# A change to a kernel

A Trainium2 kernel in raw Bass. Each change is traced through the code before it is run; then its result is given, and at the end why.

## The inputs

The reference program's inputs, by name, type and shape:

~~~text
x: float32 [4, 256, 128]
ctx_1024: float32 [4, 512, 128]
g_xattn: float32 [1]
g_ffn: float32 [1]
L0_xattn_ln_g: float32 [128]
L0_xattn_ln_b: float32 [128]
L0_xattn_cln_g: float32 [128]
L0_xattn_cln_b: float32 [128]
L0_xattn_Wq: float32 [128, 1024]
L0_xattn_Wkv: float32 [128, 128]
L0_xattn_Wo: float32 [1024, 128]
L0_xattn_Wff1: float32 [128, 1024]
L0_xattn_Wff2: float32 [512, 128]
L0_ffn_gate_w: float32 [8, 128]
L0_ffn_correction_bias: float32 [8]
L0_ffn_Wg: float32 [8, 128, 64]
L0_ffn_Wu: float32 [8, 128, 64]
L0_ffn_Wd: float32 [8, 64, 128]
L0_ffn_Wg_s: float32 [128, 64]
L0_ffn_Wu_s: float32 [128, 64]
L0_ffn_Wd_s: float32 [64, 128]
~~~

## The kernel

This version passes the check below. Parts that the changes do not touch are left out, as marked.

~~~python
from contextlib import ExitStack
import concourse.bass as bass
from concourse import mybir
P = 128
F32 = mybir.dt.float32
F16 = mybir.dt.float16
ALU = mybir.AluOpType
ACT = mybir.ActivationFunctionType
AX_X = mybir.AxisListType.X
def flamingo_gated_moe(nc, x, ctx_in, g_xattn, g_ffn, ln_g, ln_b, cln_g, cln_b, Wq, Wkv, Wo, Wff1, Wff2,
                       gate_wT, cbias, Wg, Wu, Wd, Wg_s, Wu_s, Wd_s, out):
    B, N, DIM = x.shape
    J = ctx_in.shape[1]
    INNER = Wq.shape[1]
    DH = Wkv.shape[1] // 2
    H = INNER // DH
    FF = Wff2.shape[0]
    E, _, I = Wg.shape
    NG, TKG, TOPK, ROUTE_SCALE = 4, 2, 4, 2.5
    EPG = E // NG
    assert DIM == P and 2 * DH == P and 2 * I == P and J % P == 0 and N % P == 0
    EPS = 1e-5
    SM_SCALE = DH ** -0.5
    SHIFT = 16.0
    TOK = B * N
    XT = TOK // P
    CT = B * J // P
    IT = N // P
    JT = J // P
    HP = H // 2
    FT = FF // P
    EP = E // 2
    CH = 512
    VW = 2 * DH + 1
    MB = 3
    OW = DH + 1
    UNITS = B * HP
    CHUNKS = 2 * UNITS
    PSLOTS = 6
    LAG = 2
    LEAD = 2
    QLEAD = LEAD + 2
    GP = 1
    GROUPS = HP // GP
    with ExitStack() as stack:
        def sb(name, shape, dt=F32):
            return stack.enter_context(nc.sbuf_tensor(name, shape, dt))
        def sem(name):
            return stack.enter_context(nc.semaphore(name))
        psM = stack.enter_context(nc.psum_tensor("psM", [P, MB, 512], F32))
        psS = stack.enter_context(nc.psum_tensor("psS", [P, 4, 512], F32))
        psO = stack.enter_context(nc.psum_tensor("psO", [P, 512], F32))
        banks = [psM[:, i, :] for i in range(MB)] + [psS[:, i, :] for i in range(4)] + [psO[:, :]]
        xs = sb("xs", [P, XT, DIM])
        yx = sb("yx", [P, XT, DIM])
        cs = sb("cs", [P, CT, DIM])
        stats = sb("stats", [P, XT + CT, 6])
        mv = sb("mv", [P, XT + CT, 2])
        vare = sb("vare", [P, XT + CT])
        std = sb("std", [P, XT + CT])
        rstd = sb("rstd", [P, XT + CT])
        xnT = sb("xnT", [P, 2, TOK], F16)
        xn32 = sb("xn32", [P, N])
        cnT = sb("cnT", [P, B * J])
        wq = sb("wq", [P, 2, INNER], F16)
        wf1 = sb("wf1", [P, 2, 2 * FF], F16)
        wo = sb("wo", [P, 2, HP * DIM], F16)
        wgu = sb("wgu", [P, 2, 2 * E * I], F16)
        wsm = sb("wsm", [P, 2, 2 * I + E], F16)
        wkk = sb("wkk", [P, 2 * DH])
        wv = sb("wv", [P, DH])
# ... lines 72 to 79 left out
        ident = sb("ident", [P, P])
        ident16 = sb("ident16", [P, P], F16)
        lower = sb("lower", [P, E, E])
        esel = sb("esel", [2 * E, EP, 2, I], F16)
        qa = sb("qa", [P, 2, H, N], F16)
        qb = sb("qb", [DH + 1, 2, H, N], F16)
        ka = sb("ka", [P, B * J], F16)
        kb = sb("kb", [DH + 1, B * J], F16)
        vm = sb("vm", [P, CT, VW], F16)
        mx = sb("mx", [P, B, IT, H])
        c16 = sb("c16", [P, B, IT, H], F16)
        cT = sb("cT", [2 * GP, 2, GROUPS, N], F16)
        p32 = sb("p32", [P, 4, 2 * CH])
        ph = sb("ph", [P, PSLOTS, 2 * CH], F16)
        pl = sb("pl", [P, PSLOTS, 2 * CH], F16)
        rden = sb("rden", [P, 2, 2, IT])
        on32 = sb("on32", [P, 2, IT, 2, DH])
        on = sb("on", [P, 2, 2, IT, H, DH], F16)
        oT = sb("oT", [P, 2, HP, 2, N], F16)
        act_g = sb("act_g", [P, 2, N])
        act_u = sb("act_u", [P, 2, N])
# ... lines 101 to 113 left out
        cw = sb("cw", [P, IT, E])
        cw16 = sb("cw16", [P, IT, 2 * E], F16)
        cwT = sb("cwT", [2 * E, 2, N], F16)
        wstage = p32
        x1 = xs
# ... lines 119 to 123 left out
        ld_k, ld_q = sem("ld_k"), sem("ld_q")
        ld_f, ld_o, ld_m, ld_e, ld_s = sem("ld_f"), sem("ld_o"), sem("ld_m"), sem("ld_e"), sem("ld_s")
        wh_ready, wl_ready = sem("wh_ready"), sem("wl_ready")
        consts = sem("consts")
        chain = sem("chain")
        tg_ready = sem("tg_ready")
        idents = sem("idents")
        var_ready = [sem(f"var{b}_ready") for b in range(B)]
        std_ready = [sem(f"std{b}_ready") for b in range(B)]
        rs_ready = [sem(f"rs{b}_ready") for b in range(B)]
        zx_ready = [sem(f"zx{b}_ready") for b in range(B)]
        zc_ready = [sem(f"zc{b}_ready") for b in range(B)]
        ready = [sem(f"bank{k}_ready") for k in range(8)]
        xnT_ready, cnT_ready = sem("xnT_ready"), sem("cnT_ready")
        ka_ready, kb_ready = sem("ka_ready"), sem("kb_ready")
        vh_ready, vl_ready = sem("vh_ready"), sem("vl_ready")
        qh_ready, ql_ready = sem("qh_ready"), sem("ql_ready")
        qb_ready = [[sem(f"qb{s}_{g}_ready") for g in range(GROUPS)] for s in range(2)]
        crow_ready = [[sem(f"crow{s}_{g}_ready") for g in range(GROUPS)] for s in range(2)]
        mx_ready = sem("mx_ready")
        c16_ready, cT_ready = sem("c16_ready"), sem("cT_ready")
        s_ready = sem("s_ready")
        ph_ready = sem("ph_ready")
        p32_ready = sem("p32_ready")
        pl_dve, pl_pool = sem("pl_dve"), sem("pl_pool")
        o_ready, on_ready = sem("o_ready"), sem("on_ready")
        onh_ready, onl_ready = sem("onh_ready"), sem("onl_ready")
        oT_ready = sem("oT_ready")
        th_ready = sem("th_ready")
        gated = sem("gated")
        scaled = sem("scaled")
        xa_ready = sem("xa_ready")
        x1_ready = sem("x1_ready")
        y_var_ready, y_std_ready = sem("y_var_ready"), sem("y_std_ready")
        y2_ready, y2T_ready = sem("y2_ready"), sem("y2T_ready")
        es_ready, cw_ready, cwT_ready = sem("es_ready"), sem("cw_ready"), sem("cwT_ready")
        out_ready, stored = sem("out_ready"), sem("stored")
        tasks, bank_of, order = [], [], []
        phase = []
        def task(*t):
            order.append(("task", len(tasks)))
            bank_of.append(len(tasks) % (MB if now == 1 else 8))
            tasks.append(t)
            phase.append(now)
        def maxima(u):
            b, hp = u // HP, u % HP
            return [("M", b, 2 * hp + h, it) for h in range(2) for it in range(IT)] if u < UNITS else []
        def emit(*ts):
            for t in ts:
                if t[0] in ("STAT", "ROOT", "NORM", "NEG", "SPLIT", "ST", "SQ", "WARM", "RTA", "RTB", "RTC"):
                    order.append(t)
                else:
                    task(*t)
        now = 0
        emit(("STAT", 0), ("ROOT", 0), ("NORM", 0), ("SPLIT", 0), ("XT", 0), ("CT", 0), ("STAT", 1), ("STAT", 2), ("K", 0), ("Q", 0, 0),
             ("ROOT", 1), ("NORM", 1), ("ROOT", 2), ("SPLIT", 1), *maxima(0), ("NEG", 0, 0), ("Q", 0, 1), ("C", 0, 0), ("STAT", 3), ("SPLIT", 2),
             *maxima(1), ("NEG", 0, 1), ("SPLIT", 3), ("ROOT", 3), ("Q", 0, 2), ("V", 0), ("Q", 0, 3))
        now = 1
        side = [[] for _ in range(UNITS + LAG)]
        def at(u, *ts):
            side[u].extend(ts)
        at(0, ("XT", 1), ("CT", 1))
        for b in range(1, B):
            at(HP * (b - 1), ("K", b))
            at(HP * (b - 1) + 1, ("V", b))
        at(1, ("NORM", 2))
        at(4, ("XT", 2))
# ... lines 191 to 197 left out
        for b in range(B):
            s = HP * (b + 1) + LAG
            if b < B - 1:
                at(s - 4, ("T", b, 0, 0), ("T", b, 1, 0))
                at(s, ("T", b, 0, 1), ("T", b, 1, 1))
                at(s + 1, ("W", IT * b))
            if b < B - 2:
                at(s + 2, ("W", IT * b + 1))
                at(s + 3, ("ST", b))
                at(s + 4, ("SQ", b))
                at(s + 5, ("YT", b))
                at(s + 6, ("L", b), ("E", b, 0))
                at(s + 7, ("RTA", b), ("E", b, 1))
# ... lines 211 to 216 left out
            elif b == B - 2:
                at(s + 1, ("W", IT * b + 1))
                at(s + 2, ("ST", b))
                at(s + 3, ("SQ", b))
                at(s + 4, ("YT", b))
                at(s + 5, ("L", b), ("RTA", b), ("E", b, 0))
                at(s + 6, ("RTB", b), ("E", b, 1), ("E", b, 2))
                at(s + 7, ("RTC", b), ("E", b, 3), ("E", b, 4), ("CWT", b), ("CB", b, 0), ("CB", b, 1))
            else:
                at(s - 4, ("T", b, 0, 0), ("T", b, 1, 0))
                at(s - 3, ("WA", IT * b))
                at(s - 2, ("WA", IT * b + 1))
        for u in range(UNITS + LAG):
            ms = maxima(u + LEAD)
            if u < UNITS:
                order.append(("S", u, 0))
            if u % GP == GP - 1 and u + GP < UNITS:
                emit(("C", (u + GP) // HP, (u + GP) % HP // GP))
            emit(*ms[:2])
            if 1 <= u <= UNITS:
                order.append(("PL", 2 * u - 1))
            if u >= UNITS:
                emit(*side[u])
            if u >= LAG:
                order.append(("PV", u - LAG, 0))
            if u + QLEAD < UNITS:
                emit(("Q", (u + QLEAD) // HP, (u + QLEAD) % HP))
            if u < UNITS:
                order.append(("S", u, 1))
            emit(*ms[2:])
            if ms and (u + LEAD) % GP == GP - 1:
                emit(("NEG", (u + LEAD) // HP, (u + LEAD) % HP // GP))
            if u >= LAG:
                order.append(("PV", u - LAG, 1))
                order.append(("O", u - LAG))
            if u < UNITS:
                emit(*side[u])
        now = 2
        b, c = B - 1, B - 2
        emit(("T", b, 0, 1), ("T", b, 1, 1), ("WARM",), ("WB", IT * b), ("WB", IT * b + 1), ("ST", b), ("D", IT * c), ("SQ", b),
             ("D", IT * c + 1), ("YT", b), ("L", b), ("RTA", b), ("E", b, 0), ("RTB", b), ("E", b, 1), ("RTC", b),
             ("E", b, 2), ("E", b, 3), ("E", b, 4), ("CWT", b), ("CB", b, 0), ("CB", b, 1), ("D", IT * b), ("D", IT * b + 1))
        def before(n, kinds):
            return sum(1 for t in tasks[:n] if t[0] in kinds)
        def stands(n):
            return ready[bank_of[n]], sum(1 for m in range(n + 1) if bank_of[m] == bank_of[n])
        def read_out(n):
            t = tasks[n]
            same = before(n, (t[0],)) + 1
            return {"XT": xnT_ready, "CT": cnT_ready, "K": kb_ready, "V": vl_ready, "Q": ql_ready, "M": mx_ready,
                    "C": cT_ready, "T": oT_ready, "W": x1_ready, "WA": xa_ready, "WB": x1_ready, "YT": y2T_ready, "L": es_ready, "F": gated,
                    "E": gated, "CB": scaled, "CWT": cwT_ready, "D": out_ready}[t[0]], \
                (nth(n) if t[0] in ("F", "E") else before(n, ("W", "WB")) + 1 if t[0] in ("W", "WB") else same)
        def nth(n):
            return before(n, ("F", "E")) + 1
        def gated_by(*t):
            return nth(tasks.index(t))
        def scaled_by(c, p):
            return before(tasks.index(("CB", c, p // 2)), ("CB",)) + 1
        pooled = {n for n in range(CHUNKS) if n % 8 != 3}
        def wait_split(eng, n):
            if n in pooled:
                eng.wait_ge(pl_pool, sum(1 for m in pooled if m <= n))
            else:
                eng.wait_ge(pl_dve, n + 1 - sum(1 for m in pooled if m <= n))
        splits = [(wstage[:, 0, :], wq, ld_q, 16), (wstage[:, 1, :], wf1, ld_f, 16),
# ... lines 283 to 286 left out
        def _(sp):
            x_t = x.rearrange("b (t p) d -> p (b t) d", p=P)
            for b in range(B):
# ... lines 290 to 297 left out
                if b == 1:
# ... lines 299 to 301 left out
                    sp.dma_start(wstage[:, 2, E * I:2 * E * I].rearrange("p (e i) -> p e i", e=E),
                                 Wu.rearrange("e h i -> h e i")).then_inc(ld_e, 16)
            sp.dma_start(wstage[:, 3, :].rearrange("p (h d) -> p h d", h=HP),
                         Wo.rearrange("(p r) d -> r p d", r=P)).then_inc(ld_o, 16)
            sp.dma_start(wsm32[:, 0:I], Wg_s).then_inc(ld_s, 16)
            sp.dma_start(wsm32[:, I:2 * I], Wu_s).then_inc(ld_s, 16)
            sp.dma_start(wsm32[:, 2 * I:2 * I + E], gate_wT).then_inc(ld_s, 16)
            for b in range(B):
                for g in range(GROUPS):
                    hs = slice(2 * GP * g, 2 * GP * (g + 1))
                    sp.wait_ge(ql_ready, HP * b + GP * (g + 1))
                    if b >= 2:
                        sp.wait_ge(s_ready, 2 * (HP * (b - 2) + GP * (g + 1)))
                    sp.dma_start(qb[0:DH, b % 2, hs, :], qa[0:DH, b % 2, hs, :]).then_inc(qb_ready[b % 2][g], 16)
                    sp.wait_ge(cT_ready, GROUPS * b + g + 1)
                    sp.dma_start(qb[DH:DH + 1, b % 2, hs, :], cT[:, b % 2, g, :]).then_inc(crow_ready[b % 2][g], 16)
                    if b == 0 and g == 1:
                        sp.dma_start(wf2[:, :, :], Wff2.rearrange("(p r) d -> r p d", r=P)).then_inc(ld_m, 16)
# ... lines 320 to 328 left out
        def _(pool):
            nc.gpsimd.memset(ident[:, :], 0.0).then_inc(idents, 1)
            nc.gpsimd.memset(ident16[:, :], 0.0).then_inc(idents, 1)
            pool.wait_ge(idents, 2)
            for m in (ident, ident16):
# ... lines 334 to 349 left out
            for item in order:
                if item[0] == "NORM" and item[1] > 0:
                    b = item[1]
                    pool.wait_ge(rs_ready[b], 1)
# ... lines 354 to 361 left out
                elif item[0] == "SPLIT":
# ... lines 363 to 365 left out
                    nc.gpsimd.tensor_tensor(w[:, 1, :], src, w[:, 0, :], ALU.subtract).then_inc(wl_ready, 1)
                    if k == len(splits) - 1:
                        pool.wait_ge(wh_ready, k + 2)
                        nc.gpsimd.tensor_tensor(wsm[:, 1, :], wsm32[:, :], wsm[:, 0, :], ALU.subtract).then_inc(wl_ready, 1)
                elif item[0] == "O":
                    u = item[1]
                    b, hp = u // HP, u % HP
                    pool.wait_ge(onh_ready, u + 1)
                    nc.gpsimd.tensor_tensor(on[:, 1, b % 2, :, 2 * hp:2 * hp + 2, :], on32[:, u % 2, :, :, :],
                                            on[:, 0, b % 2, :, 2 * hp:2 * hp + 2, :], ALU.subtract).then_inc(onl_ready, 1)
                elif item[0] == "S":
                    n = 2 * item[1] + item[2]
                    if n in pooled:
                        if n >= PSLOTS:
                            pool.wait_ge(o_ready, item[1] - 2)
                        pool.wait_ge(ph_ready, n + 1)
                        nc.gpsimd.tensor_tensor(pl[:, n % PSLOTS, :], p32[:, n % 4, :], ph[:, n % PSLOTS, :],
                                                ALU.subtract).then_inc(pl_pool, 1)
        @block.tensor
        def _(pe):
            def mm(o, l, r, start=True, stop=True):
                return nc.tensor.matmul(o, l, r, start=start, stop=stop)
            def mm_split(o, w, xt, start=True, stop=True):
                mm(o, w[0], xt[0], start, False)
                mm(o, w[1], xt[0], False, False)
                return mm(o, w[0], xt[1], False, stop)
            pe.wait_ge(idents, 4)
            for item in order:
                if item[0] == "S":
                    _, u, jp = item
                    n, b, hp = 2 * u + jp, u // HP, u % HP
                    if hp % GP == 0 and jp == 0:
                        pe.wait_ge(qb_ready[b % 2][hp // GP], 16 * (b // 2 + 1))
                        pe.wait_ge(crow_ready[b % 2][hp // GP], 16 * (b // 2 + 1))
                        pe.wait_ge(kb_ready, b + 1)
                    if n == 0:
                        pe.wait_ge(consts, 7)
                    if n < 2:
                        for k in range(MB + 2 * n, MB + 2 * n + 2):
                            first = [m for m in range(len(tasks)) if bank_of[m] == k and phase[m] == 0]
                            pe.wait_ge(*read_out(first[-1]))
                    else:
                        pe.wait_ge(ph_ready, n - 1)
                    for j in range(2):
                        k0 = b * J + (2 * jp + j) * P
                        o = psS[:, 2 * (n % 2) + j, :]
                        mm(o, ka[:, k0:k0 + P], qa[:, b % 2, 2 * hp:2 * hp + 2, :], stop=False)
                        last = mm(o, kb[:, k0:k0 + P], qb[:, b % 2, 2 * hp:2 * hp + 2, :], start=False)
                    last.then_inc(s_ready, 1)
                elif item[0] == "PV":
                    _, u, h = item
                    b = u // HP
                    if h == 0:
                        wait_split(pe, 2 * u)
                        wait_split(pe, 2 * u + 1)
                        pe.wait_ge(ph_ready, 2 * u + 2)
                        pe.wait_ge(vl_ready, b + 1)
                        if u >= 1:
                            pe.wait_ge(on_ready, u)
                        else:
                            first = [m for m in range(len(tasks)) if bank_of[m] == MB + 4 and phase[m] == 0]
                            pe.wait_ge(*read_out(first[-1]))
                    for it in range(IT):
                        g = (h * IT + it) * OW
                        o = psO[:, g:g + OW]
                        for jt in range(JT):
                            n = (2 * u + jt // 2) % PSLOTS
                            c0 = (jt % 2) * CH + h * N + it * P
                            v = vm[:, JT * b + jt, :]
                            mm(o, ph[:, n, c0:c0 + P], v[:, 0:OW], start=(jt == 0), stop=False)
                            mm(o[:, 0:DH], ph[:, n, c0:c0 + P], v[:, OW:VW], start=False, stop=False)
                            last = mm(o, pl[:, n, c0:c0 + P], v[:, 0:OW], start=False, stop=(jt == JT - 1))
                    if h == 1:
                        last.then_inc(o_ready, 1)
                elif item[0] == "task":
                    n = item[1]
                    t, k = tasks[n], bank_of[n]
                    o, b, c = banks[k], t[1], t[1]
                    earlier = [m for m in range(n) if bank_of[m] == k]
                    if k < MB or (earlier and phase[earlier[-1]] == phase[n]):
                        if earlier:
                            pe.wait_ge(*read_out(earlier[-1]))
                    elif k < MB + 4 and phase[n] == 2:
                        pe.wait_ge(ph_ready, CHUNKS)
                    elif phase[n] == 2:
                        pe.wait_ge(on_ready, UNITS)
                    if t[0] == "XT":
                        pe.wait_ge(zx_ready[b], 1)
                        for i in range(IT):
                            last = nc.tensor.transpose(o[:, i * P:(i + 1) * P], yx[:, IT * b + i, :], ident[:, :])
                    elif t[0] == "CT":
                        pe.wait_ge(zc_ready[b], 1)
                        for i in range(JT):
                            last = nc.tensor.transpose(o[:, i * P:(i + 1) * P], cs[:, JT * b + i, :], ident[:, :])
                    elif t[0] == "K":
                        if b == 0:
                            pe.wait_ge(ld_k, 48)
                        pe.wait_ge(cnT_ready, b + 1)
                        last = mm(o, wkk[:, :], cnT[:, b * J:(b + 1) * J])
                    elif t[0] == "V":
                        pe.wait_ge(cnT_ready, b + 1)
                        for i in range(JT):
                            k0 = b * J + i * P
                            last = mm(o[:, i * DH:(i + 1) * DH], cnT[:, k0:k0 + P], wv[:, :])
                    elif t[0] == "Q":
                        pe.wait_ge(wl_ready, 1)
                        pe.wait_ge(xnT_ready, b + 1)
                        last = mm_split(o[:, 0:N], [wq[:, i, t[2] * P:(t[2] + 1) * P] for i in range(2)],
                                        [xnT[:, i, b * N:(b + 1) * N] for i in range(2)])
                    elif t[0] == "M":
                        _, _, h, it = t
                        pe.wait_ge(ka_ready, b + 1)
                        pe.wait_ge(ql_ready, HP * b + h // 2 + 1)
                        last = mm(o, qa[:, b % 2, h, it * P:(it + 1) * P], ka[:, b * J:(b + 1) * J])
                    elif t[0] == "C":
                        g = t[2]
                        hs = slice(2 * GP * g, 2 * GP * (g + 1))
                        pe.wait_ge(c16_ready, GROUPS * b + g + 1)
                        o16 = o.bitcast(F16)
                        for it in range(IT):
                            last = nc.tensor.transpose(o16[0:2 * GP, it * P:(it + 1) * P], c16[:, b, it, hs], ident16[:, :])
                    elif t[0] == "F":
                        ft = t[2]
                        pe.wait_ge(wl_ready, 2)
                        pe.wait_ge(xnT_ready, b + 1)
                        for half in range(2):
                            f0 = (1 - half) * FF + ft * P
                            last = mm_split(o[:, half * N:(half + 1) * N], [wf1[:, i, f0:f0 + P] for i in range(2)],
                                            [xnT[:, i, b * N:(b + 1) * N] for i in range(2)])
                    elif t[0] == "T":
                        _, _, it, half = t
                        pe.wait_ge(onl_ready, HP * b + HP // 2 * (half + 1))
                        o16 = o.bitcast(F16)
                        for i in range(8):
                            hp = 4 * half + i % 4
                            last = nc.tensor.transpose(
                                o16[:, i * P:(i + 1) * P],
                                on[:, i // 4, b % 2, it, 2 * hp:2 * hp + 2, :].rearrange("p h d -> p (h d)"), ident16[:, :])
                    elif t[0] in ("W", "WA", "WB"):
                        tt = t[1]
                        hps = {"W": range(HP), "WA": range(HP // 2), "WB": range(HP // 2, HP)}[t[0]]
                        pe.wait_ge(gated, gated_by("F", tt // IT, FT - 1))
                        pe.wait_ge(ld_m, 64)
                        pe.wait_ge(wl_ready, 4)
                        tc = slice(tt * P, (tt + 1) * P)
                        if t[0] != "WB":
                            for ft in range(FT):
                                mm(o[:, 0:DIM], ffT[:, ft, tc], wf2[:, ft, :], start=(ft == 0), stop=False)
                        pe.wait_ge(oT_ready, 4 * (tt // IT) + (2 if t[0] == "WA" else 4))
                        for hp in hps:
                            last = mm_split(o[:, 0:DIM], [oT[:, i, hp, tt // IT % 2, (tt % IT) * P:(tt % IT + 1) * P]
                                                          for i in range(2)],
                                            [wo[:, i, hp * DIM:(hp + 1) * DIM] for i in range(2)],
                                            start=(t[0] == "WB" and hp == hps[0]), stop=(hp == hps[-1]))
                    elif t[0] == "YT":
                        pe.wait_ge(y2_ready, c + 1)
                        for i in range(IT):
                            last = nc.tensor.transpose(o[:, i * P:(i + 1) * P], yx[:, IT * c + i, :], ident[:, :])
                    elif t[0] == "L":
                        pe.wait_ge(wl_ready, 5)
                        pe.wait_ge(y2T_ready, c + 1)
                        for i in range(IT):
                            t0 = c * N + i * P
# ... lines 529 to 547 left out
                    elif t[0] == "D":
                        tt = t[1]
                        tc = slice(tt * P, (tt + 1) * P)
                        pe.wait_ge(gated, gated_by("E", tt // IT, EP))
                        mm(o[:, 0:DIM], hS[:, tc], wds[:, :], stop=False)
                        for p in range(EP):
                            pe.wait_ge(scaled, scaled_by(tt // IT, p))
                            last = mm(o[:, 0:DIM], ffT[:, p, tc], wd[:, p, :], start=False, stop=(p == EP - 1))
                    last.then_inc(ready[k], 1)
        @block.scalar
        def _(act):
# ... lines 559 to 565 left out
            def sqrt_of(sl):
                return nc.scalar.activation(std[:, sl], vare[:, sl], ACT.Sqrt)
            for item in order:
                if item[0] == "ROOT":
                    b = item[1]
                    act.wait_ge(var_ready[b], 1)
                    sqrt_of(slice(XT + JT * b, XT + JT * (b + 1)))
                    sqrt_of(slice(IT * b, IT * (b + 1))).then_inc(std_ready[b], 1)
                    if b == 0:
                        act.wait_ge(ld_p, 96)
# ... lines 576 to 586 left out
                elif item[0] == "SQ":
                    c = item[1]
                    act.wait_ge(y_var_ready, c + 1)
                    sqrt_of(slice(IT * c, IT * (c + 1))).then_inc(y_std_ready, 1)
                elif item[0] == "S":
                    _, u, jp = item
# ... lines 593 to 605 left out
                elif item[0] == "task":
# ... lines 607 to 621 left out
                    elif t[0] == "Q":
                        p, s = t[2], b % 2
                        if b >= 2 and p % GP == 0:
                            act.wait_ge(qb_ready[s][p // GP], 16 * (b // 2))
                        act.wait_ge(*stands(n))
                        nc.scalar.activation(qa[0:DH, s, 2 * p, :], o[0:DH, 0:N], ACT.Copy)
                        nc.scalar.activation(qa[0:DH, s, 2 * p + 1, :], o[DH:P, 0:N], ACT.Copy).then_inc(qh_ready, 1)
                    elif t[0] in ("F", "E"):
                        act.wait_ge(*stands(n))
                        g, rows = nth(n), (I if t[0] == "E" and t[2] == EP else P)
                        if g > 2:
                            act.wait_ge(gated, g - 2)
                        if t[0] == "E" and b == B - 1:
                            nc.scalar.activation(act_u[0:rows, g % 2, :], o[0:rows, 0:N], ACT.Silu).then_inc(th_ready, 1)
                        else:
                            nc.scalar.activation(act_g[0:rows, g % 2, :], o[0:rows, 0:N], ACT.Tanh, scale=0.5).then_inc(th_ready, 1)
                    elif t[0] == "T":
                        _, _, it, half = t
                        act.wait_ge(*stands(n))
                        if b >= 2:
                            act.wait_ge(x1_ready, IT * (b - 1))
                        nc.scalar.activation(oT[:, :, 4 * half:4 * half + 4, b % 2, it * P:(it + 1) * P],
                                             o.bitcast(F16).rearrange("p (k h c) -> p k h c", k=2, h=4),
                                             ACT.Copy).then_inc(oT_ready, 1)
                    elif t[0] == "L":
                        act.wait_ge(*stands(n))
                        if c >= 1:
                            act.wait_ge(cw_ready, c)
                        nc.scalar.activation(es[:, :, :], o[:, 0:IT * E].rearrange("p (t e) -> p t e", e=E), ACT.Exp,
                                             scale=-1.0).then_inc(es_ready, 1)
                    elif t[0] == "CWT":
                        act.wait_ge(*stands(n))
                        if c >= 2:
                            act.wait_ge(scaled, scaled_by(c - 2, EP - 1))
                        nc.scalar.activation(cwT[:, c % 2, :], o.bitcast(F16)[0:2 * E, 0:N], ACT.Copy).then_inc(cwT_ready, 1)
        @block.vector
        def _(dve):
            done = [0]
            def step(ins):
                done[0] += 1
                ins.then_inc(chain, 1)
                dve.wait_ge(chain, done[0])
            def statistics(tiles):
                for i, src in tiles:
                    last = nc.vector.bn_stats(stats[:, i, :], src)
                step(last)
                for i, _ in tiles:
                    last = nc.vector.bn_aggr(mv[:, i, :], stats[:, i, :])
                step(last)
            def plus_eps(sl):
                return nc.vector.tensor_scalar(vare[:, sl], mv[:, sl, 1], EPS, None, ALU.add)
            def inverse(sl):
                return nc.vector.reciprocal(rstd[:, sl], std[:, sl])
            def normalise(dst, src, i):
                return nc.vector.tensor_scalar(dst, src, mv[:, i, 0:1], rstd[:, i:i + 1], ALU.subtract, ALU.mult)
            pair = [P, IT, E, E]
            def route_groups(c):
                gpair = [P, IT, NG, NG]
                dve.wait_ge(es_ready, c + 1)
                step(nc.vector.tensor_scalar(es[:, :, :], es[:, :, :], 1.0, None, ALU.add))
                step(nc.vector.reciprocal(sc[:, :, :], es[:, :, :]))
                step(nc.vector.tensor_tensor(scc[:, :, :], sc[:, :, :],
                                             cb[:, :].unsqueeze(1).broadcast_to([P, IT, E]), ALU.add))
                step(nc.vector.tensor_reduce(grp[:, :, :], scc[:, :, :].rearrange("p t (g m) -> p t g m", m=EPG),
# ... lines 686 to 697 left out
            def route_ranks(c):
                other, own = choice[:, :, :].unsqueeze(2).broadcast_to(pair), choice[:, :, :].unsqueeze(3).broadcast_to(pair)
                nc.vector.tensor_tensor(cmpA[:, :, :, :], other, own, ALU.is_gt)
                step(nc.vector.tensor_tensor(cmpB[:, :, :, :], other, own, ALU.is_equal))
                step(nc.vector.tensor_tensor(cmpB[:, :, :, :], cmpB[:, :, :, :],
                                             lower[:, :, :].unsqueeze(1).broadcast_to(pair), ALU.mult))
                step(nc.vector.tensor_tensor(cmpA[:, :, :, :], cmpA[:, :, :, :], cmpB[:, :, :, :], ALU.add))
                step(nc.vector.tensor_reduce(rank[:, :, :], cmpA[:, :, :, :], AX_X, ALU.add))
                step(nc.vector.tensor_scalar(rank[:, :, :], rank[:, :, :], float(TOPK), None, ALU.is_lt))
# ... lines 707 to 719 left out
            for item in order:
# ... lines 721 to 747 left out
                elif item[0] == "NEG":
                    _, b, g = item
                    hs = slice(2 * GP * g, 2 * GP * (g + 1))
                    dve.wait_ge(mx_ready, 2 * GP * IT * (GROUPS * b + g + 1))
                    nc.vector.tensor_scalar(c16[:, b, :, hs], mx[:, b, :, hs], -1.0 / SHIFT, None,
                                            ALU.mult).then_inc(c16_ready, 1)
                elif item[0] == "ST":
                    c = item[1]
                    dve.wait_ge(x1_ready, IT * (c + 1))
                    statistics([(i, x1[:, i, :]) for i in range(IT * c, IT * (c + 1))])
                    plus_eps(slice(IT * c, IT * (c + 1))).then_inc(y_var_ready, 1)
                elif item[0] == "SQ":
                    c = item[1]
# ... lines 761 to 779 left out
                elif item[0] == "O":
                    u = item[1]
                    b, hp = u // HP, u % HP
                    dve.wait_ge(o_ready, u + 1)
                    if u >= 2:
                        dve.wait_ge(onl_ready, u - 1)
                    o = psO[:, 0:2 * IT * OW].rearrange("p (h t w) -> p h t w", h=2, w=OW)
                    step(nc.vector.reciprocal(rden[:, u % 2, :, :], o[:, :, :, DH]))
                    nc.vector.tensor_tensor(
                        on32[:, u % 2, :, :, :].rearrange("p t h d -> p h t d"), o[:, :, :, 0:DH],
                        rden[:, u % 2, :, :].unsqueeze(3).broadcast_to([P, 2, IT, DH]), ALU.mult).then_inc(on_ready, 1)
                    dve.wait_ge(on_ready, u + 1)
                    if b >= 2 and hp == 0:
                        dve.wait_ge(oT_ready, 4 * (b - 1))
                    nc.vector.tensor_copy(on[:, 0, b % 2, :, 2 * hp:2 * hp + 2, :], on32[:, u % 2, :, :, :]).then_inc(onh_ready, 1)
                elif item[0] == "task":
                    n = item[1]
                    t = tasks[n]
                    o, b, c = banks[bank_of[n]], t[1], t[1]
                    if t[0] == "XT":
                        dve.wait_ge(*stands(n))
                        cols = slice(b * N, (b + 1) * N)
                        step(nc.vector.tensor_scalar(xn32[:, :], o[:, 0:N], lnp[:, 0:1], lnp[:, 1:2], ALU.mult, ALU.add))
                        step(nc.vector.tensor_copy(xnT[:, 0, cols], xn32[:, :]))
                        nc.vector.tensor_tensor(xnT[:, 1, cols], xn32[:, :], xnT[:, 0, cols],
                                                ALU.subtract).then_inc(xnT_ready, 1)
                    elif t[0] == "K":
                        dve.wait_ge(ka_ready, b + 1)
                        cols = slice(b * J, (b + 1) * J)
                        nc.vector.tensor_tensor(kb[0:DH, cols], o[0:DH, :], ka[0:DH, cols],
                                                ALU.subtract).then_inc(kb_ready, 1)
                    elif t[0] == "V":
                        dve.wait_ge(vh_ready, b + 1)
                        nc.vector.tensor_tensor(vm[:, JT * b:JT * (b + 1), OW:VW],
                                                o[:, 0:JT * DH].rearrange("p (t d) -> p t d", d=DH),
                                                vm[:, JT * b:JT * (b + 1), 0:DH], ALU.subtract).then_inc(vl_ready, 1)
                    elif t[0] == "Q":
                        p, s = t[2], b % 2
                        dve.wait_ge(qh_ready, HP * b + p + 1)
                        nc.vector.tensor_tensor(qa[DH:P, s, 2 * p, :], o[0:DH, 0:N], qa[0:DH, s, 2 * p, :], ALU.subtract)
                        nc.vector.tensor_tensor(qa[DH:P, s, 2 * p + 1, :], o[DH:P, 0:N], qa[0:DH, s, 2 * p + 1, :],
                                                ALU.subtract).then_inc(ql_ready, 1)
                    elif t[0] == "M":
                        _, _, h, it = t
                        dve.wait_ge(*stands(n))
                        nc.vector.tensor_reduce(mx[:, b, it, h:h + 1], o, AX_X, ALU.max).then_inc(mx_ready, 1)
                    elif t[0] == "C":
                        g = t[2]
                        dve.wait_ge(*stands(n))
                        if b >= 2:
                            dve.wait_ge(crow_ready[b % 2][g], 16 * (b // 2))
                        nc.vector.tensor_copy(cT[:, b % 2, g, :], o.bitcast(F16)[0:2 * GP, 0:N]).then_inc(cT_ready, 1)
                    elif t[0] == "WA":
                        tt = t[1]
                        dve.wait_ge(*stands(n))
                        nc.vector.scalar_tensor_tensor(x1[:, tt, :], o[:, 0:DIM], tg[:, 0:1], xs[:, tt, :],
                                                       ALU.mult, ALU.add).then_inc(xa_ready, 1)
                    elif t[0] in ("W", "WB"):
                        tt = t[1]
                        if t[0] == "WB":
                            dve.wait_ge(xa_ready, tt - IT * (B - 1) + 1)
                        dve.wait_ge(*stands(n))
                        dve.wait_ge(tg_ready, 1)
                        nc.vector.scalar_tensor_tensor(x1[:, tt, :], o[:, 0:DIM], tg[:, 0:1], xs[:, tt, :],
                                                       ALU.mult, ALU.add).then_inc(x1_ready, 1)
                    elif t[0] == "YT":
                        dve.wait_ge(*stands(n))
                        cols = slice(c * N, (c + 1) * N)
                        step(nc.vector.tensor_copy(y2T[:, 0, cols], o[:, 0:N]))
                        nc.vector.tensor_tensor(y2T[:, 1, cols], o[:, 0:N], y2T[:, 0, cols], ALU.subtract).then_inc(y2T_ready, 1)
                    elif t[0] in ("F", "E"):
                        g, rows = nth(n), (I if t[0] == "E" and t[2] == EP else P)
                        dst = hS[:, b * N:(b + 1) * N] if rows == I else ffT[:, t[2], b * N:(b + 1) * N]
                        dve.wait_ge(th_ready, g)
                        if t[0] == "E" and b == B - 1:
                            nc.vector.tensor_tensor(dst, o[0:rows, N:2 * N], act_u[0:rows, g % 2, :],
                                                    ALU.mult).then_inc(gated, 1)
                        else:
                            step(nc.vector.scalar_tensor_tensor(act_u[0:rows, g % 2, :], act_g[0:rows, g % 2, :], 1.0,
                                                                o[0:rows, 0:N], ALU.add, ALU.mult))
                            nc.vector.scalar_tensor_tensor(dst, o[0:rows, N:2 * N], 0.5, act_u[0:rows, g % 2, :],
                                                           ALU.mult, ALU.mult).then_inc(gated, 1)
                    elif t[0] == "CB":
                        dve.wait_ge(*stands(n))
                        dve.wait_ge(gated, gated_by("E", c, 2 * t[2] + 1))
                        hid = ffT[:, 2 * t[2]:2 * t[2] + 2, c * N:(c + 1) * N]
                        nc.vector.tensor_tensor(hid, hid, o.rearrange("p (e c) -> p e c", e=2), ALU.mult).then_inc(scaled, 1)
# ... lines 867 to 870 left out
_INS = ["x", "ctx_1024", "g_xattn", "g_ffn", "L0_xattn_ln_g", "L0_xattn_ln_b", "L0_xattn_cln_g", "L0_xattn_cln_b",
        "L0_xattn_Wq", "L0_xattn_Wkv", "L0_xattn_Wo", "L0_xattn_Wff1", "L0_xattn_Wff2", "L0_ffn_gate_w",
        "L0_ffn_correction_bias", "L0_ffn_Wg", "L0_ffn_Wu", "L0_ffn_Wd", "L0_ffn_Wg_s", "L0_ffn_Wu_s", "L0_ffn_Wd_s"]
def kernel(**inputs):
# ... lines 875 to 880 left out
    for name in _INS:
# ... lines 882 to 886 left out
        args.append(nc.dram_tensor(f"in_{name}", a.shape, _mybir.dt.from_np(a.dtype), kind="ExternalInput").ap())
    shape = _np.asarray(inputs["x"]).shape
    args.append(nc.dram_tensor("out_x", shape, _mybir.dt.float32, kind="ExternalOutput").ap())
# ... lines 890 to 893 left out
~~~

## The check

Each version is built for the chip and then run in the instruction-level simulator with its race detector on. The run must end, and the outputs must be finite and agree with the reference within bounds. A version can fail by a data race, a semaphore race, a deadlock, NaN or inf, wrong values, a read of memory that it has not written, or a refusal by the build. The simulator fills memory that was never written with NaN and refuses most reads of bytes that still belong to an earlier tile.

## Change 1, to the kernel above

~~~diff
--- before.py
+++ after.py
@@ -50,7 +50,9 @@
         psM = stack.enter_context(nc.psum_tensor("psM", [P, MB, 512], F32))
         psS = stack.enter_context(nc.psum_tensor("psS", [P, 4, 512], F32))
         psO = stack.enter_context(nc.psum_tensor("psO", [P, 512], F32))
-        banks = [psM[:, i, :] for i in range(MB)] + [psS[:, i, :] for i in range(4)] + [psO[:, :]]
+        banks = [psM[:, i, :] for i in range(MB)] + [psS[:, i, :] for i in range(4)]
+        SPARE = len(banks)
+        banks.append(psO[:, 2 * IT * OW:2 * IT * OW + P])
         xs = sb("xs", [P, XT, DIM])
         yx = sb("yx", [P, XT, DIM])
         cs = sb("cs", [P, CT, DIM])
@@ -133,7 +135,7 @@
         rs_ready = [sem(f"rs{b}_ready") for b in range(B)]
         zx_ready = [sem(f"zx{b}_ready") for b in range(B)]
         zc_ready = [sem(f"zc{b}_ready") for b in range(B)]
-        ready = [sem(f"bank{k}_ready") for k in range(8)]
+        ready = [sem(f"bank{k}_ready") for k in range(len(banks))]
         xnT_ready, cnT_ready = sem("xnT_ready"), sem("cnT_ready")
         ka_ready, kb_ready = sem("ka_ready"), sem("kb_ready")
         vh_ready, vl_ready = sem("vh_ready"), sem("vl_ready")
@@ -159,10 +161,16 @@
         es_ready, cw_ready, cwT_ready = sem("es_ready"), sem("cw_ready"), sem("cwT_ready")
         out_ready, stored = sem("out_ready"), sem("stored")
         tasks, bank_of, order = [], [], []
+        turn = [0]
         phase = []
         def task(*t):
             order.append(("task", len(tasks)))
-            bank_of.append(len(tasks) % (MB if now == 1 else 8))
+            if t[0] in ("C", "W", "WA"):
+                bank_of.append(SPARE)
+            else:
+                ring = MB if now == 1 else MB + 4
+                bank_of.append(turn[0] % ring)
+                turn[0] += 1
             tasks.append(t)
             phase.append(now)
         def maxima(u):
@@ -422,9 +430,6 @@
                         pe.wait_ge(vl_ready, b + 1)
                         if u >= 1:
                             pe.wait_ge(on_ready, u)
-                        else:
-                            first = [m for m in range(len(tasks)) if bank_of[m] == MB + 4 and phase[m] == 0]
-                            pe.wait_ge(*read_out(first[-1]))
                     for it in range(IT):
                         g = (h * IT + it) * OW
                         o = psO[:, g:g + OW]
@@ -442,13 +447,11 @@
                     t, k = tasks[n], bank_of[n]
                     o, b, c = banks[k], t[1], t[1]
                     earlier = [m for m in range(n) if bank_of[m] == k]
-                    if k < MB or (earlier and phase[earlier[-1]] == phase[n]):
+                    if k < MB or k == SPARE or (earlier and phase[earlier[-1]] == phase[n]):
                         if earlier:
                             pe.wait_ge(*read_out(earlier[-1]))
-                    elif k < MB + 4 and phase[n] == 2:
+                    elif phase[n] == 2:
                         pe.wait_ge(ph_ready, CHUNKS)
-                    elif phase[n] == 2:
-                        pe.wait_ge(on_ready, UNITS)
                     if t[0] == "XT":
                         pe.wait_ge(zx_ready[b], 1)
                         for i in range(IT):
~~~

### Trace

1. The diff, hunk by hunk.
   - `banks` keeps psM 0..2 and psS 3..6. Entry 7 becomes `SPARE`, `psO[:, 2*IT*OW : 2*IT*OW+P]`, in place of all of psO.
   - `ready` is sized by `len(banks)`.
   - `task` sends "C", "W" and "WA" to SPARE. All other tasks take turns by `turn`, over MB banks in phase 1 and MB+4 in phases 0 and 2.
   - PV of unit 0 loses its wait for the last phase-0 reader of bank 7.
   - A SPARE task always waits for the reader of the previous SPARE task. Phase 2 loses its wait on `on_ready, UNITS`.

2. Sizes. F writes `o[:, half*N:(half+1)*N]` in one 512-column bank, so N is at most 256. The schedule issues `IT * b + 1`, so IT = 2 and N = 256. DH = 64 and OW = 65. PV uses psO columns 0..259 (g = 0, 65, 130, 195) and SPARE is 260..387, inside 512. C writes `o16[0:2, 0:256]`: 128 fp32 words are 256 fp16, an exact fit. W and WA write `o[:, 0:DIM]`, 128 columns. The start is element-aligned. Bytes do not overlap and nothing is out of bounds.

3. Semaphores. `len(banks)` is 8, as before. `ready[7]` is incremented only by PE, in task order, and `stands(n)` counts tasks by `bank_of`, so SPARE counts stay correct. `read_out` yields `cT_ready`, `x1_ready` or `xa_ready`, all incremented by DVE in its own order. No semaphore race appears here.

4. Ring coverage. S with n < 2 takes `first[-1]` for banks 3..6. Phase 0 ring tasks are XT, CT, K, Q, 4 M, Q, 4 M, Q, V, Q, which is 16 over 7 banks, so every bank has an entry. In phase 2, banks 3..6 still wait `ph_ready, CHUNKS` on first use and banks 0..2 wait for the earlier reader. The removed `on_ready, UNITS` wait guarded psO from phase-2 tasks, but none of C, W or WA is issued in phase 2, so nothing uses psO there.

5. Could the new waits form a cycle? Each points to a task earlier in the shared `order`, which PE, ACT and DVE all walk. A SPARE wait reaches only an earlier DVE item. No cycle is visible.

6. Do accumulation groups break, since psO now hosts two kinds of output? A `start=True` clears the written bits of the whole bank in the touched quadrants, and a 2-byte transpose does so as well. Each PV group (one `it`, all `jt`) is issued without another task inside. Each W or WA runs from its first ft to its last hp without a PV inside. WB opens its own group with start, in another bank. PE matmuls run in program order, and finished sums keep their data when bits are cleared. Values survive.

7. Remaining question: what orders two engines within the psO bank? The Trainium skill's PSUM page says a PE write and a VectorE read in the same bank and 32-partition quadrant must not coincide, even at disjoint columns, and that guarding should be by bank rather than by address. Before the change, a phase-1 psO access had only PV and O: PV waits `on_ready, u`, O waits `o_ready, u+1`, and every pair is ordered.

8. C's read against PV. HP is 8, since T uses `hp = 4 * half + i % 4` for halves 0 and 1. At loop trip u = 2, PE issues S(2,0), C(0,3), two M tasks, then PV(0,0). DVE handles C(0,3) with `nc.vector.tensor_copy(cT[...], o.bitcast(F16)[0:2 * GP, 0:N])`, reading psO partitions 0..1. PV(0,0) writes psO columns 0..64 on all 128 partitions, quadrant 0 included.
   - Its waits are the splits of chunks 0 and 1, `ph_ready, 2`, `vl_ready, 1`, and, with the `else` gone, nothing for psO.
   - The two M tasks wait for the ring tasks three turns back. C takes no turn, so both of those precede C(0,3).
   - S(2,0) stands before C.
   No printed wait reaches `cT_ready` 4 before PV(0,0). PE does not order itself with DVE's read, so the pair is unordered.

9. The same at a middle trip, u = 10: C(1,3), two M, PV(8,0). The wait is `on_ready, 8`, met by O(7), which DVE executes in trip 9, before C(1,3) in trip 10. The splits of chunks 16 and 17 belong to a unit two trips back. The read of C(1,3) is again uncovered. The side lists are emitted after O for u < UNITS, so partly unprinted lists put no task between C and PV here.

10. The opposite direction: C's write against O's read. At trip 3, PE issues C(0,4) after `c16_ready, 5` and `cT_ready, 4`. NEG(0,4) stands in trip 2 before O(0) in DVE order, and so does the read of C(0,3). Neither proves that O(0) has read psO. A side task in trip 2 could add an ordering through a ring wait, and part of those lists is left out, so this pair is not settled.

11. W against O. W(IT*b) is emitted in `side[s+1]`, after `PV(s-1,1)` and O(s-1). W waits for `gated`, `ld_m`, `wl_ready`, `oT_ready` and the previous SPARE reader, usually a C read earlier in the same trip. None is `on_ready, s`. The reciprocal and multiply of O(s-1) read psO on all partitions as soon as PV finishes, just when PE is free to go on to W's matmuls. In reverse, DVE's `scalar_tensor_tensor` reads W's sum from psO, and it is the C of the next trip that waits for `x1_ready`, ahead of that trip's PV. So that read is covered by C's wait while a C follows, unlike C's own read.

12. Weighing. Bytes, counts, groups and semaphores hold. The fault is that psO is now used by PE writes and DVE reads whose order nothing fixes, first at C(0,3)'s read against PV(0,0), and again in every similar trip and at W against O. A bank-level check should report this ahead of any value comparison, as a PSUM bank conflict. Values would probably agree if that check looked only at bytes, which is what remains of the chance to pass.

Verdict before the run: it fails with a data race (chance of passing: 17 in 100).

### Result

The version failed with a data race.

~~~text
PsumBankConflict: PSUM bank conflict (core 0): DVE READ(psO) and the earlier PE WRITE(psO) both use PSUM bank 7, partitions 0-31, and nothing orders them: the earlier instruction is PE instruction #109 and engine DVE is only synchronized with PE instructions through #90.
Prior Instruction I-745 :  PE Matmult out=[dt.float32@psO_set+65:[[512, 128], [1, 64]]] in=[dt.float16@vm_set+194:[[2064, 128], [1, 64]], dt.float16@ph_set+640:[[6144, 128], [1, 128]]] start_tensor_calc=False stop_tensor_calc=False tile_size=(128, 128) tile_position=(0, 0) 
Current Instruction I-5287 : DVE TensorCopy wait:S[bank7_ready]>=4 out=[dt.float16@cT_set+768:[[4096, 2], [1, 256]]] in=[dt.float16@psO_set+520:[[1024, 2], [1, 256]]]  update:S[cT_ready]++1
~~~

## Trying a fix

Step 8 found it: PE instruction #109, writing at `psO_set+65`, belongs to PV(0,0); the DVE TensorCopy waiting for `bank7_ready` at 4 reads C(0,3), ordered only through PE #90. PV must await the latest SPARE reader, and SPARE tasks `on_ready`, for steps 9 to 11.

~~~diff
--- before.py
+++ after.py
@@ -399,4 +399,5 @@
                 return mm(o, w[0], xt[1], False, stop)
             pe.wait_ge(idents, 4)
+            spare, played = None, 0
             for item in order:
                 if item[0] == "S":
@@ -431,4 +432,6 @@
                         if u >= 1:
                             pe.wait_ge(on_ready, u)
+                        if spare is not None:
+                            pe.wait_ge(*read_out(spare))
                     for it in range(IT):
                         g = (h * IT + it) * OW
@@ -443,4 +446,5 @@
                     if h == 1:
                         last.then_inc(o_ready, 1)
+                        played = u + 1
                 elif item[0] == "task":
                     n = item[1]
@@ -453,4 +457,8 @@
                     elif phase[n] == 2:
                         pe.wait_ge(ph_ready, CHUNKS)
+                    if k == SPARE:
+                        if played:
+                            pe.wait_ge(on_ready, played)
+                        spare = n
                     if t[0] == "XT":
                         pe.wait_ge(zx_ready[b], 1)
~~~

PE now enters psO only after DVE has finished the previous read there, in both directions, and no SPARE task stands between the two halves of a PV. Both waits name DVE work earlier in `order`, so a cycle is unlikely, and no semaphore is added. The remaining risk is a second fault: the new ring assignment may have dropped an ordering that another buffer relied on, perhaps in a line left out. Chance of passing: 83 in 100.

The patched version passed the check.

The patched version passed in the simulator and was not run on a chip. The patch cures the fault and keeps the SPARE placement: before each change between PV and a SPARE task on psO, PE now waits for the reader of what it wrote there. It gives up the overlap of those DVE reads with PE's next writes to psO. The run did not test the two waits apart. The reported pair needs the `read_out(spare)` wait: up to PV(0,0) `played` is 0, so the other wait adds nothing there. The `on_ready, played` wait is not shown by a run to be needed.

## Why change 1 failed

The rule, in the message and the Trainium skill's PSUM page, is that order is owed per bank and 32-partition quadrant, not per byte. Before the change no phase-1 task used psO. `pe.wait_ge(on_ready, u)` was then enough, because O was the only reader, and the `else` and `pe.wait_ge(on_ready, UNITS)` guarded the borders to phases 0 and 2.

A chip would be exposed too: by that page an overlap raises `PSUM_COLLISION` (status 1004) and mostly corrupts the read. Whether the two overlap in time there was not run.

The trace in hindsight. The verdict of a data race was right. Step 8 decided it, with the exact pair that the message names. One detail of step 8 is false: PV(0,0) covers both `it` values and writes psO columns 0..129, not 0..64, and the blamed matmul is in the second block, at column 65. The verdict does not depend on it.

The recount agrees: columns 0..259 and 260..387, 16 ring tasks in phase 0, and 2 + 12 + 3 + 2 = 19 PE matmuls from the end of C(0,3) to the blamed one, which equals 109 − 90.

The result settles the doubt that a bank check might look only at bytes. For the failing version step 10 stays open, because it rests on left-out side tasks. W against O in step 11 was not reported, since the run stopped earlier, and left-out side tasks ahead of W could order that pair too, so it also stays open. In the patched version `on_ready, played` orders both pairs. Step 12's guess that values would agree was not tested on the failing version.

To carry over. When a change puts a task into the unused columns of a PSUM bank that another loop writes, check that waits, direct or through other engines, order each other engine's access there against every PE write to the same bank and quadrant. Waits sized for the old sole reader need not cover the new one.
